# A change to a kernel

A Trainium2 kernel in Tile for eight cores. Each change is traced through the code before it is run; then its result is given, and at the end why.

## The reference

~~~python
import numpy as np
import jax
import jax.numpy as jnp
def _softmax(x, axis=-1):
    return jax.nn.softmax(x, axis=axis)
def _gelu(x):
    return jax.nn.gelu(x, approximate=True)
def _silu(x):
    return jax.nn.silu(x)
def _sigmoid(x):
    return jax.nn.sigmoid(x)
def _layernorm(x, axis=-1, eps=1e-05):
    m = jnp.mean(x, axis=axis, keepdims=True)
    v = jnp.var(x, axis=axis, keepdims=True)
    return (x - m) / jnp.sqrt(v + eps)
def _scatter_add(tgt, idx, src, axis=0):
    return tgt.at[idx].add(src)
def _segment_sum(src, seg, n):
    return jax.ops.segment_sum(src, seg, n)
kernel_name = 'mk_flamingo_gated_d1_seqx_r8_808dc8'
def setup_float32(seed: int=0):
    np.random.seed(seed)
    _w = jnp.asarray
    def _rec_inputs():
        import jax
        import jax.numpy as jnp
        _rk = jax.random.key(0)
        x = 7.22e-05 + 1 * jax.random.normal(jax.random.fold_in(_rk, 1), (2, 512, 128), jnp.float32)
        _lenS = 512 - jax.random.randint(jax.random.fold_in(_rk, 7), (2,), 0, max(1, 512 // 4) + 1, jnp.int32)
        _lenS2 = 32 - jax.random.randint(jax.random.fold_in(_rk, 8), (2,), 0, max(1, 32 // 4) + 1, jnp.int32)
        _ctx_1024P = jax.random.normal(jax.random.fold_in(_rk, 11), (2, 16, 128), jnp.float32)
        _ctx_1024c = jax.random.dirichlet(jax.random.fold_in(_rk, 511), 0.3 * jnp.ones((16,), jnp.float32), (2, 32))
        _ctx_1024t = jnp.einsum('bsk,bkd->bsd', _ctx_1024c, _ctx_1024P)
        _ctx_1024t = _ctx_1024t * jax.lax.rsqrt(jnp.mean(jnp.square(_ctx_1024t)) + 1e-12) * 0.953939
        ctx_1024 = 4.13588e-05 + 0.999923 * (_ctx_1024t + 0.3 * jax.random.normal(jax.random.fold_in(_rk, 611), (2, 32, 128), jnp.float32))
        _g = jax.random.normal(jax.random.fold_in(_rk, 9001), (2, 1), jnp.float32)
        _g = jnp.sign(_g) * jnp.maximum(jnp.abs(_g), 1.0) + (_g == 0) * 1.0
        g_xattn = _g[0]
        g_ffn = _g[1]
        return (x, ctx_1024, g_xattn, g_ffn)
    x, ctx_1024, g_xattn, g_ffn = _rec_inputs()
    def _L0_xattn_setup():
        import jax, jax.numpy as jnp
        import numpy as np
        EMBED = 128
        HEADS = 16
        HEAD_DIM = EMBED // HEADS
        key = jax.random.key(0)
        ks = jax.random.split(key, 10)
        B, N, M = (4, 256, 256)
        s = 1.0 / np.sqrt(EMBED)
        return {'xq': jax.random.normal(ks[0], (B, N, EMBED), jnp.float32), 'xk': jax.random.normal(ks[1], (B, M, EMBED), jnp.float32), 'xv': jax.random.normal(ks[2], (B, M, EMBED), jnp.float32), 'Wq': jax.random.normal(ks[3], (EMBED, EMBED), jnp.float32) * s, 'bq': jnp.zeros((EMBED,), jnp.float32), 'Wk': jax.random.normal(ks[4], (EMBED, EMBED), jnp.float32) * s, 'bk': jnp.zeros((EMBED,), jnp.float32), 'Wv': jax.random.normal(ks[5], (EMBED, EMBED), jnp.float32) * s, 'bv': jnp.zeros((EMBED,), jnp.float32), 'Wo': jax.random.normal(ks[6], (EMBED, EMBED), jnp.float32) * s}
    _L0_xattn_all = _L0_xattn_setup()
    _L0_xattn_in = {k: v for k, v in _L0_xattn_all.items() if k in ('Wq', 'bq', 'Wk', 'bk', 'Wv', 'bv', 'Wo')}
    del _L0_xattn_all
    def _L0_ffn_setup():
        import jax, jax.numpy as jnp
        import numpy as np
        HIDDEN = 128
        INTER = 512
        N_EXPERTS = 8
        TOP_K = 2
        INIT_STD = 0.02
        key = jax.random.key(0)
        ks = jax.random.split(key, 6)
        x = jax.random.normal(ks[0], (2, 128, HIDDEN), dtype=jnp.float32)
        Wg = jax.random.normal(ks[1], (N_EXPERTS, HIDDEN), dtype=jnp.float32) * INIT_STD
        W1 = jax.random.normal(ks[2], (N_EXPERTS, HIDDEN, INTER), dtype=jnp.float32) * INIT_STD
        b1 = jnp.zeros((N_EXPERTS, INTER), dtype=jnp.float32)
        W2 = jax.random.normal(ks[3], (N_EXPERTS, INTER, HIDDEN), dtype=jnp.float32) * INIT_STD
        b2 = jnp.zeros((N_EXPERTS, HIDDEN), dtype=jnp.float32)
        return {'x': x, 'Wg': Wg, 'W1': W1, 'b1': b1, 'W2': W2, 'b2': b2}
    _L0_ffn_all = _L0_ffn_setup()
    _L0_ffn_in = {k: v for k, v in _L0_ffn_all.items() if k in ('Wg', 'W1', 'b1', 'W2', 'b2')}
    del _L0_ffn_all
    return {'x': x, 'ctx_1024': ctx_1024, 'g_xattn': g_xattn, 'g_ffn': g_ffn, 'L0_xattn_Wq': _L0_xattn_in['Wq'], 'L0_xattn_bq': _L0_xattn_in['bq'], 'L0_xattn_Wk': _L0_xattn_in['Wk'], 'L0_xattn_bk': _L0_xattn_in['bk'], 'L0_xattn_Wv': _L0_xattn_in['Wv'], 'L0_xattn_bv': _L0_xattn_in['bv'], 'L0_xattn_Wo': _L0_xattn_in['Wo'], 'L0_ffn_Wg': _L0_ffn_in['Wg'], 'L0_ffn_W1': _L0_ffn_in['W1'], 'L0_ffn_b1': _L0_ffn_in['b1'], 'L0_ffn_W2': _L0_ffn_in['W2'], 'L0_ffn_b2': _L0_ffn_in['b2']}
def reference_float32(x, ctx_1024, g_xattn, g_ffn, L0_xattn_Wq, L0_xattn_bq, L0_xattn_Wk, L0_xattn_bk, L0_xattn_Wv, L0_xattn_bv, L0_xattn_Wo, L0_ffn_Wg, L0_ffn_W1, L0_ffn_b1, L0_ffn_W2, L0_ffn_b2):
    import jax
    import jax.numpy as jnp
    def _L0_xattn_ref(xq, xk, xv, Wq, bq, Wk, bk, Wv, bv, Wo):
        import jax, jax.numpy as jnp
        import numpy as np
        EMBED = 128
        HEADS = 16
        HEAD_DIM = EMBED // HEADS
        B, N, _ = xq.shape
        M = xk.shape[1]
        scale = HEAD_DIM ** (-0.5)
        q = (xq @ Wq.T + bq).reshape(B, N, HEADS, HEAD_DIM).transpose(0, 2, 1, 3)
        k = (xk @ Wk.T + bk).reshape(B, M, HEADS, HEAD_DIM).transpose(0, 2, 1, 3)
        v = (xv @ Wv.T + bv).reshape(B, M, HEADS, HEAD_DIM).transpose(0, 2, 1, 3)
        scores = jnp.einsum('bhnd,bhmd->bhnm', q, k) * scale
        weights = jax.nn.softmax(scores, axis=-1)
        out = jnp.einsum('bhnm,bhmd->bhnd', weights, v)
        out = out.transpose(0, 2, 1, 3).reshape(B, N, EMBED)
        return out @ Wo.T
    def _L0_ffn_ref(x, Wg, W1, b1, W2, b2):
        import jax, jax.numpy as jnp
        import numpy as np
        HIDDEN = 128
        INTER = 512
        N_EXPERTS = 8
        TOP_K = 2
        INIT_STD = 0.02
        orig_shape = x.shape
        xt = x.reshape(-1, HIDDEN)
        T = xt.shape[0]
        logits = xt @ Wg.T
        topk_logits, topk_idx = jax.lax.top_k(logits, TOP_K)
        w = jax.nn.softmax(topk_logits, axis=-1)
        rows = jnp.arange(T)[:, None]
        gates = jnp.zeros((T, N_EXPERTS), xt.dtype).at[rows, topk_idx].add(w)
        h = jnp.einsum('th,ehi->tei', xt, W1) + b1
        h = jax.nn.gelu(h, approximate=False)
        o = jnp.einsum('tei,eih->teh', h, W2) + b2
        y = jnp.einsum('te,teh->th', gates, o)
        return y.reshape(orig_shape)
    x = x + jnp.tanh(g_xattn[0]) * _L0_xattn_ref(_layernorm(x, axis=-1), ctx_1024, ctx_1024, L0_xattn_Wq, L0_xattn_bq, L0_xattn_Wk, L0_xattn_bk, L0_xattn_Wv, L0_xattn_bv, L0_xattn_Wo)
    x = x + jnp.tanh(g_ffn[0]) * _L0_ffn_ref(_layernorm(x, axis=-1), L0_ffn_Wg, L0_ffn_W1, L0_ffn_b1, L0_ffn_W2, L0_ffn_b2)
    return x
_drawn_inputs = setup_float32
def setup_float32(seed=0):
    import zlib
    import numpy as np
    out = dict(_drawn_inputs(seed))
    spreads = {'L0_xattn_bq': (0.0, 0.347),
     'L0_xattn_bk': (0.0, 0.8),
     'L0_xattn_bv': (0.0, 0.1),
     'L0_ffn_b1': (0.0, 0.562),
     'L0_ffn_b2': (0.0, 0.1)}
    factors = {}
    for name, (base, spread) in spreads.items():
        noise = np.random.default_rng([zlib.crc32(name.encode()), seed]).standard_normal(out[name].shape)
        drawn = base * np.exp(spread * noise) if base else spread * noise
        out[name] = jnp.asarray(drawn.astype(out[name].dtype))
    for name, factor in factors.items():
        out[name] = (out[name] * factor).astype(out[name].dtype)
    return out
def setup_inputs():
    return {k: jnp.asarray(v).astype(jnp.bfloat16) for k, v in setup_float32(0).items()}
def reference(**inputs):
    out = reference_float32(**{k: v.astype(jnp.float32) for k, v in inputs.items()})
    return jax.tree.map(lambda v: v.astype(jnp.bfloat16), out)
~~~

## The kernel

This version passes the check below.

~~~python
import numpy as np
import ml_dtypes
from concourse import mybir
import concourse.bass as bass
BF = mybir.dt.bfloat16
F32 = mybir.dt.float32
U32 = mybir.dt.uint32
ACT = mybir.ActivationFunctionType
ALU = mybir.AluOpType
AX = mybir.AxisListType
ENG = mybir.EngineType
def input_shard_spec():
    return {
        "x": (("core_a",), ("core_b", "hbm"), None),
        "ctx_1024": (("core_a",), None, None),
    }
def kernel(tc, ins, outs):
    with tc.sbuf_pool(name="sb", bufs=1) as sb, tc.psum_pool(name="ps", bufs=1) as ps:
        body(tc, ins, outs, sb, ps)
def body(tc, ins, outs, sb, ps):
    nc = tc.nc
    out = outs[0]
    x, ctx = ins["x"], ins["ctx_1024"]
    Wq, Wk, Wv, Wo = (ins["L0_xattn_" + n] for n in ("Wq", "Wk", "Wv", "Wo"))
    bq, bk, bv = (ins["L0_xattn_" + n] for n in ("bq", "bk", "bv"))
    Wg, W1, b1, W2, b2 = (ins["L0_ffn_" + n] for n in ("Wg", "W1", "b1", "W2", "b2"))
    V, A, P, T, SY = nc.vector, nc.scalar, nc.gpsimd, nc.tensor, nc.sync
    every = sb.tile([128, 1024], BF, name="every")
    with tc.manual_schedule(engines={ENG.PE, ENG.Activation, ENG.DVE, ENG.Pool, ENG.SP}):
        def S(shape, dt, name):
            return sb.tile(shape, dt, name=name)
        def bank(n, dt, name):
            return ps.tile([128, 512 if dt == F32 else 1024], dt, name=name, offset=2048 * n)
        def mm(o, l, r, start, stop):
            return T.matmul(o, l, r, start=start, stop=stop, skip_group_check=True)
        x_sb = S([128, 128], BF, "x_sb")
        ctx_sb = S([128, 128], BF, "ctx_sb")
        wk_sb, wq_sb, wv_sb, wo_sb = (S([128, 128], BF, n) for n in ("wk_sb", "wq_sb", "wv_sb", "wo_sb"))
        bkc, bvc = (S([128, 1], BF, n) for n in ("bkc", "bvc"))
        bqB = S([128, 128], BF, "bqB")
        gc = S([128, 2], BF, "gc")
        BR = S([128, 512], BF, "BR")
        wg_sb = S([128, 128], BF, "wg_sb")
        b2_sb = S([128, 128], BF, "b2_sb")
        w1_sb = S([128, 8, 512], BF, "w1_sb")
        w2_sb = S([128, 8, 4, 128], BF, "w2_sb")
        dummy = S([128, 512], BF, "dummy")
        ident = S([128, 128], BF, "ident")
        mask16 = S([128, 16], BF, "mask16")
        em = S([128, 4, 16], BF, "em")
        ones = S([128, 128], BF, "ones")
        eps = S([128, 1], F32, "eps")
        A.preload_act_table_set("natural_log_exp_and_others")
        V.memset(dummy[:], 0.0)
        V.memset(ident[:], 0.0)
        V.memset(mask16[:], 1.0)
        V.memset(em[:], 1.0)
        V.memset(eps[:], 1e-5)
        V.memset(ctx_sb[32:64, :], 0.0)
        V.memset(ctx_sb[64:128, :], 0.0)
        V.memset(BR[:], 0.0)
        V.memset(wg_sb[:], 0.0)
        V.memset(b2_sb[:], 0.0)
        V.memset(ones[:], 1.0)
        SY.dma_start(out=x_sb[:], in_=x[0])
        SY.dma_start(out=wk_sb[:], in_=Wk[:, :])
        SY.dma_start(out=wq_sb[:], in_=Wq[:, :])
        SY.dma_start(out=ctx_sb[0:32, :], in_=ctx[0])
        SY.dma_start(out=bkc[:], in_=bk[:].unsqueeze(1))
        SY.dma_start(out=bqB[:], in_=bq[:].unsqueeze(0).to_broadcast([128, 128]))
        SY.dma_start(out=wv_sb[:], in_=Wv[:, :])
        SY.dma_start(out=BR[0:8, :], in_=b1[:, :])
        SY.dma_start(out=gc[:, 0:1], in_=ins["g_xattn"][:].unsqueeze(0).to_broadcast([128, 1]))
        SY.dma_start(out=wo_sb[:], in_=Wo[:, :])
        SY.dma_start(out=bvc[:], in_=bv[:].unsqueeze(1))
        SY.dma_start(out=wg_sb[0:8, :], in_=Wg[:, :])
        SY.dma_start(out=gc[:, 1:2], in_=ins["g_ffn"][:].unsqueeze(0).to_broadcast([128, 1]))
        for e in range(0, 8, 2):
            SY.dma_start(out=w1_sb[:, e:e + 2, :], in_=W1[e:e + 2].rearrange("e h i -> h e i"))
        SY.dma_start(out=b2_sb[0:8, :], in_=b2[:, :])
        for e in range(0, 8, 2):
            SY.dma_start(out=w2_sb[:, e:e + 2], in_=W2[e:e + 2].rearrange("e (p c) h -> p e c h", c=4))
        P.affine_select(out=ident[:], in_=ident[:], compare_op=ALU.not_equal, fill=1.0, base=0,
                        pattern=[[-1, 128]], channel_multiplier=1)
        P.affine_select(out=mask16[:], in_=mask16[:], compare_op=ALU.is_ge, fill=0.0, base=0,
                        pattern=[[-8, 16]], channel_multiplier=1)
        P.affine_select(out=mask16[:], in_=mask16[:], compare_op=ALU.is_ge, fill=0.0, base=7,
                        pattern=[[8, 16]], channel_multiplier=-1)
        kmask = S([128, 16, 32], BF, "kmask")
        P.tensor_copy(kmask[:], mask16[:].unsqueeze(2).to_broadcast([128, 16, 32]))
        P.affine_select(out=em[:], in_=em[:], compare_op=ALU.is_ge, fill=0.0, base=0,
                        pattern=[[128, 4], [-32, 16]], channel_multiplier=1)
        P.affine_select(out=em[:], in_=em[:], compare_op=ALU.is_ge, fill=0.0, base=31,
                        pattern=[[-128, 4], [32, 16]], channel_multiplier=-1)
        ef = S([128, 4, 16, 8], BF, "ef")
        for j in range(4):
            P.tensor_copy(ef[:, j], em[:, j].unsqueeze(2).to_broadcast([128, 16, 8]))
        cent = S([128, 128], BF, "cent")
        P.tensor_scalar(cent[:], ident[:], -1.0 / 128, None, op0=ALU.add)
        iota = S([128, 8], F32, "iota")
        P.iota(iota[:], pattern=[[1, 8]], base=0, channel_multiplier=0, allow_small_or_imprecise_dtypes=True)
        wb = bank(5, F32, "wb")
        def warm(k, n=512):
            for _ in range(k):
                mm(wb[:, 0:n], dummy[:, 0:128], dummy[:, 0:n], True, True)
        def sel(r, n):
            return ident[:, r:r + 1].to_broadcast([128, n])
        b1v = BR[:].rearrange("e (p c) -> e p c", c=4)
        hp = {}
        hbank = (5, 6, 7, 2, 3, 0, 1, 4)
        def prefill(e):
            hp[e] = bank(hbank[e], F32, "hp%d" % e)
            for c in range(4):
                mm(hp[e][:, 128 * c:128 * c + 128], b1v[:, :, c], sel(e, 128), c == 0, False)
        warm(4)
        warm(2, 128)
        st1 = S([128, 6], F32, "st1")
        V.bn_stats(st1[:], x_sb[:])
        mv1 = S([128, 2], F32, "mv1")
        V.bn_aggr(mv1[:], st1[:])
        ln1, r1, s1 = (S([128, 1], F32, n) for n in ("ln1", "r1", "s1"))
        A.activation(ln1[:], mv1[:, 1:2], ACT.Ln, bias=eps[:])
        A.activation(r1[:], ln1[:], ACT.Exp, scale=-0.5)
        A.activation(s1[:], ln1[:], ACT.Exp, scale=0.5)
        xc = S([128, 128], BF, "xc")
        V.tensor_scalar(xc[:], x_sb[:], mv1[:, 0:1], None, op0=ALU.subtract)
        t0 = bank(0, BF, "t0")
        T.transpose(t0[:, 0:128], wk_sb[:], ident[:])
        wkT = S([128, 128], BF, "wkT")
        A.copy(wkT[:], t0[:, 0:128])
        warm(2, 128)
        t2 = bank(2, BF, "t2")
        T.transpose(t2[:, 0:128], wq_sb[:], ident[:])
        t3 = bank(1, BF, "t3")
        T.transpose(t3[:, 0:128], xc[:], ident[:])
        wqT = S([128, 128], BF, "wqT")
        A.copy(wqT[:], t2[:, 0:128])
        t1 = bank(3, BF, "t1")
        T.transpose(t1[:, 0:128], ctx_sb[:], ident[:])
        dg1 = S([128, 128], BF, "dg1")
        V.tensor_scalar(dg1[:], ident[:], r1[:], None, op0=ALU.mult)
        xcT = S([128, 128], BF, "xcT")
        V.tensor_copy(xcT[:], t3[:, 0:128])
        ctxT = S([128, 4, 32], BF, "ctxT")
        V.tensor_copy(ctxT[:], t1[:, 0:32].unsqueeze(1).to_broadcast([128, 4, 32]))
        dgs = S([128, 128], BF, "dgs")
        V.tensor_scalar(dgs[:], ident[:], s1[:], None, op0=ALU.mult)
        rb = bank(4, F32, "rb")
        mm(rb[:, 0:128], ones[:], dg1[:], True, True)
        q0 = bank(0, F32, "q0")
        mm(q0[:, 0:128], wqT[:], xcT[:], True, False)
        kt = bank(1, F32, "kt")
        mm(kt[:, 0:32], wkT[:], ctxT[:, 0], True, True)
        ktb = S([128, 32], BF, "ktb")
        A.activation(ktb[:], kt[:, 0:32], ACT.Identity, bias=bkc[:])
        mm(q0[:, 0:128], bqB[:], dgs[:], False, True)
        rbs = S([128, 128], F32, "rbs")
        V.tensor_copy(rbs[:], rb[:, 0:128])
        qT = S([128, 128], BF, "qT")
        V.tensor_tensor(qT[:], q0[:, 0:128], rbs[:], op=ALU.mult)
        KB = S([128, 16, 32], BF, "KB")
        for i in range(2):
            V.tensor_tensor(KB[:, 8 * i:8 * i + 8], ktb[:].unsqueeze(1).to_broadcast([128, 8, 32]),
                            kmask[:, 8 * i:8 * i + 8], op=ALU.mult)
        KBf = KB[:].rearrange("p h m -> p (h m)")
        xtp = bank(7, BF, "xtp")
        T.transpose(xtp[:, 0:128], x_sb[:], ident[:])
        t5 = bank(5, BF, "t5")
        T.transpose(t5[:, 0:128], wv_sb[:], ident[:])
        wvT = S([128, 128], BF, "wvT")
        A.copy(wvT[:], t5[:, 0:128])
        sA, sB = bank(2, F32, "sA"), bank(3, F32, "sB")
        sTA, sTB = bank(1, F32, "sTA"), bank(4, F32, "sTB")
        nm = S([128, 16], BF, "nm")
        nmx = S([128, 16, 32], BF, "nmx")
        nmxf = nmx[:].rearrange("p h m -> p (h m)")
        pT = S([128, 512], BF, "pT")
        for i, s in enumerate((sA, sB)):
            mm(s[:, 0:256], qT[:], KBf[:, 256 * i:256 * i + 256], True, True)
            V.tensor_reduce(nm[:, 8 * i:8 * i + 8], s[:, 0:256].rearrange("p (h m) -> p h m", h=8), AX.X, ALU.max,
                            negate=True)
            A.copy(nmx[:, 8 * i:8 * i + 8], nm[:, 8 * i:8 * i + 8].unsqueeze(2).to_broadcast([128, 8, 32]))
        for i, s in enumerate((sTA, sTB)):
            for j in range(2):
                k = 256 * i + 128 * j
                mm(s[:, 128 * j:128 * j + 128], KBf[:, k:k + 128], qT[:], j == 0, False)
        v4 = bank(6, F32, "v4")
        mm(v4[:, 0:128], ctxT[:].rearrange("p j m -> p (j m)"), wvT[:], True, True)
        wop = bank(5, F32, "wop")
        mm(wop[:, 0:128], wo_sb[:], cent[:], True, True)
        mm(wop[:, 128:256], wo_sb[:], ident[:], False, True)
        for i, s in enumerate((sTA, sTB)):
            for j in range(2):
                k = 256 * i + 128 * j
                mm(s[:, 128 * j:128 * j + 128], nmxf[:, k:k + 128], ident[:], False, j == 1)
            A.activation(pT[:, 256 * i:256 * i + 256], s[:, 0:256], ACT.Exp, scale=8 ** -0.5)
        tg = S([128, 2], F32, "tg")
        A.activation(tg[:], gc[:], ACT.Exp, scale=2.0)
        v4b = S([128, 128], BF, "v4b")
        V.tensor_copy(v4b[:], v4[:, 0:128])
        VB = S([128, 4, 128], BF, "VB")
        V.tensor_tensor(VB[:], v4b[:].unsqueeze(1).to_broadcast([128, 4, 128]),
                        ef[:].rearrange("p j h d -> p j (h d)"), op=ALU.mult)
        xT = S([128, 128], BF, "xT")
        V.tensor_copy(xT[:], xtp[:, 0:128])
        V.tensor_scalar(tg[:], tg[:], 1e30, 1.0, op0=ALU.min, op1=ALU.add)
        V.reciprocal(tg[:], tg[:])
        V.tensor_scalar(tg[:], tg[:], -2.0, 1.0, op0=ALU.mult, op1=ALU.add)
        woT = S([128, 256], BF, "woT")
        V.tensor_scalar(woT[:], wop[:, 0:256], tg[:, 0:1], None, op0=ALU.mult)
        hg = S([128, 2], F32, "hg")
        V.tensor_scalar(hg[:, 0:1], tg[:, 1:2], 0.5, None, op0=ALU.mult)
        V.tensor_scalar(hg[:, 1:2], tg[:, 1:2], -0.5, None, op0=ALU.mult)
        prefill(1)
        smp, otp = bank(2, F32, "smp"), bank(3, F32, "otp")
        for j in range(4):
            mm(smp[:, 0:128], ef[:, j].rearrange("p h d -> p (h d)"), pT[:, 128 * j:128 * j + 128], j == 0, j == 3)
        for j in range(4):
            mm(otp[:, 0:128], VB[:, j], pT[:, 128 * j:128 * j + 128], j == 0, j == 3)
        lsm = S([128, 128], F32, "lsm")
        A.activation(lsm[:], smp[:, 0:128], ACT.Ln)
        rsm = S([128, 128], F32, "rsm")
        A.activation(rsm[:], lsm[:], ACT.Exp, scale=-1.0)
        bvb = bvc[:].to_broadcast([128, 128])
        x2c, x2r = bank(0, F32, "x2c"), bank(1, F32, "x2r")
        mm(x2c[:, 0:128], xT[:], cent[:], True, False)
        mm(x2r[:, 0:128], xT[:], ident[:], True, False)
        mm(x2c[:, 0:128], bvb, woT[:, 0:128], False, False)
        mm(x2r[:, 0:128], bvb, woT[:, 128:256], False, False)
        T.transpose(xtp[:, 128:256], wg_sb[:], ident[:])
        wgT = S([128, 8], BF, "wgT")
        V.tensor_copy(wgT[:], xtp[:, 128:136])
        prefill(0)
        oT = S([128, 128], BF, "oT")
        V.tensor_tensor(oT[:], otp[:, 0:128], rsm[:], op=ALU.mult)
        mm(x2c[:, 0:128], oT[:], woT[:, 0:128], False, True)
        mm(x2r[:, 0:128], oT[:], woT[:, 128:256], False, True)
        sq = S([128, 128], F32, "sq")
        ss = S([128, 1], F32, "ss")
        A.activation(sq[:], x2c[:, 0:128], ACT.Square, accum_out=ss[:])
        x2s = S([128, 128], F32, "x2s")
        V.tensor_copy(x2s[:], x2r[:, 0:128])
        ln2 = S([128, 1], F32, "ln2")
        r2 = S([128, 1], F32, "r2")
        A.activation(ln2[:], ss[:], ACT.Ln, scale=1.0 / 128, bias=eps[:])
        A.activation(r2[:], ln2[:], ACT.Exp, scale=-0.5)
        A.preload_act_table_set("gelu_and_others")
        prefill(2)
        prefill(3)
        prefill(4)
        prefill(6)
        xm = S([128, 128], BF, "xm")
        V.tensor_scalar(xm[:], x2c[:, 0:128], r2[:], None, op0=ALU.mult)
        xmp = bank(4, BF, "xmp")
        T.transpose(xmp[:, 0:128], xm[:], ident[:])
        xmT = S([128, 128], BF, "xmT")
        V.tensor_copy(xmT[:], xmp[:, 0:128])
        prefill(5)
        hT = {}
        def up(e):
            w1v = w1_sb[:, e, :].rearrange("k (p c) -> k p c", c=4)
            for c in range(4):
                mm(hp[e][:, 128 * c:128 * c + 128], w1v[:, :, c], xmT[:], False, c == 3)
            hT[e] = S([128, 512], BF, "hT%d" % e)
            A.activation(hT[e][:], hp[e][:], ACT.Gelu)
        acc = {0: x2s, 1: None}
        mine = S([128, 128], BF, "mine")
        def down(e):
            o = bank(hbank[e if e < 7 else 0], F32, "o%d" % e)[:, 0:128]
            mm(o, sel(e, 128), b2_sb[:], True, False)
            for c in range(4):
                mm(o, hT[e][:, 128 * c:128 * c + 128], w2_sb[:, e, c], False, c == 3)
            if e == 1:
                na = S([128, 128], F32, "acc1")
                V.tensor_scalar(na[:], o, G[:, 1:2], None, op0=ALU.mult)
                acc[1] = na
                return
            if e == 6:
                na = S([128, 128], F32, "acc_s")
                V.tensor_tensor(na[:], acc[0][:], acc[1][:], op=ALU.add)
                acc[0] = acc[1] = na
            na = mine if e == 7 else S([128, 128], F32, "acc%d" % e)
            V.scalar_tensor_tensor(na[:], o, G[:, e:e + 1], acc[e % 2][:], op0=ALU.mult, op1=ALU.add)
            acc[e % 2] = na
            if e == 6:
                acc[1] = na
        up(0)
        lgp = bank(4, F32, "lgp")
        mm(lgp[:, 0:8], xmT[:], wgT[:], True, True)
        lg = S([128, 8], F32, "lg")
        V.tensor_copy(lg[:], lgp[:, 0:8])
        top = S([128, 8], F32, "top")
        V.max(top[:], lg[:])
        dl = S([128, 1], F32, "dl")
        V.tensor_tensor(dl[:], top[:, 0:1], top[:, 1:2], op=ALU.subtract)
        up(1)
        th = S([128, 1], F32, "th")
        A.activation(th[:], dl[:], ACT.Tanh, scale=0.5)
        idx = S([128, 8], U32, "idx")
        V.max_index(idx[:], top[:], lg[:])
        idf = S([128, 2], F32, "idf")
        V.tensor_copy(idf[:], idx[:, 0:2])
        wab = S([128, 2], F32, "wab")
        V.tensor_scalar(wab[:, 0:1], th[:], hg[:, 0:1], hg[:, 0:1], op0=ALU.mult, op1=ALU.add)
        V.tensor_scalar(wab[:, 1:2], th[:], hg[:, 1:2], hg[:, 0:1], op0=ALU.mult, op1=ALU.add)
        g1 = S([128, 8], F32, "g1")
        V.tensor_scalar(g1[:], iota[:], idf[:, 0:1], wab[:, 0:1], op0=ALU.is_equal, op1=ALU.mult)
        g2 = S([128, 8], F32, "g2")
        V.tensor_scalar(g2[:], iota[:], idf[:, 1:2], wab[:, 1:2], op0=ALU.is_equal, op1=ALU.mult)
        G = S([128, 8], F32, "G")
        V.tensor_tensor(G[:], g1[:], g2[:], op=ALU.add)
        up(2)
        up(3)
        up(4)
        prefill(7)
        up(5)
        down(0)
        up(6)
        down(1)
        up(7)
        for e in range(2, 8):
            down(e)
    with tc.collective(replica_groups=[list(range(8))], shared_outs=[every[:]], sems=1) as cc:
        (recv,) = cc.sems
        n = cc.remote_dma_broadcast_einops(every[:], mine[:], remote_sem=recv,
                                           repeat="R (a b) f -> S (R a) (b f)", sizes={"b": 8})
        cc.wait_inc(recv, n, acquire=[every[:]])
    of = out[:, :, :].flatten().rearrange("(p f) -> p f", p=128)
    nc.sync.dma_start(out=of, in_=every[:])
~~~

## The check

Each version is built for the chip and then run in the instruction-level simulator with its race detector on. The run must end, and the outputs must be finite and agree with the reference within bounds. A version can fail by a data race, a semaphore race, a deadlock, NaN or inf, wrong values, a read of memory that it has not written, or a refusal by the build. The simulator fills memory that was never written with NaN and refuses most reads of bytes that still belong to an earlier tile. Tile gives a tile its slot at its first write; tiles of one tag take their slots in the order in which the code first writes them, while other ready work may be reordered; a deadlock over slots is found when the kernel is built.

## Change 1, to the kernel above

~~~diff
--- before.py
+++ after.py
@@ -2,6 +2,7 @@
 import ml_dtypes
 from concourse import mybir
 import concourse.bass as bass
+from concourse.libnrt import PhysicalAddress, get_dma_mask_from_physical, logical_to_physical_core_id
 BF = mybir.dt.bfloat16
 F32 = mybir.dt.float32
 U32 = mybir.dt.uint32
@@ -25,7 +26,7 @@
     bq, bk, bv = (ins["L0_xattn_" + n] for n in ("bq", "bk", "bv"))
     Wg, W1, b1, W2, b2 = (ins["L0_ffn_" + n] for n in ("Wg", "W1", "b1", "W2", "b2"))
     V, A, P, T, SY = nc.vector, nc.scalar, nc.gpsimd, nc.tensor, nc.sync
-    every = sb.tile([128, 1024], BF, name="every")
+    gat = nc.dram_tensor("gat", [1024, 128], BF)
     with tc.manual_schedule(engines={ENG.PE, ENG.Activation, ENG.DVE, ENG.Pool, ENG.SP}):
         def S(shape, dt, name):
             return sb.tile(shape, dt, name=name)
@@ -320,10 +321,19 @@
         up(7)
         for e in range(2, 8):
             down(e)
-    with tc.collective(replica_groups=[list(range(8))], shared_outs=[every[:]], sems=1) as cc:
+    of = out[:, :, :].flatten().rearrange("(p f) -> p f", p=128)
+    lg2ph = [[logical_to_physical_core_id(k, node, trn_type="TRN2") for k in range(128)] for node in range(4)]
+    with tc.collective(replica_groups=[list(range(8))], shared_outs=[gat[:, :]], sems=1) as cc:
         (recv,) = cc.sems
-        n = cc.remote_dma_broadcast_einops(every[:], mine[:], remote_sem=recv,
-                                           repeat="R (a b) f -> S (R a) (b f)", sizes={"b": 8})
-        cc.wait_inc(recv, n, acquire=[every[:]])
-    of = out[:, :, :].flatten().rearrange("(p f) -> p f", p=128)
-    nc.sync.dma_start(out=of, in_=every[:])
+        for arm in tc.SwitchCoreId([ENG.Pool, ENG.SP]):
+            rank = arm.logical % 8
+            dst = lg2ph[arm.node_id_4][arm.logical - rank]
+            pa = PhysicalAddress.from_phys(dst)
+            mask = get_dma_mask_from_physical(arm.pa.phys, dst)
+            cc.remote_dma(gat[rank * 128:rank * 128 + 128, :], mine[:], remote_sem=recv, pid=pa.pnc,
+                          routing_id=pa.rid, dma_engine_mask=mask)
+            if rank == 0:
+                n = sum(bin(get_dma_mask_from_physical(lg2ph[arm.node_id_4][arm.logical + r], dst)).count("1")
+                        for r in range(8))
+                cc.wait_inc(recv, n, acquire=[gat[:, :]])
+                nc.sync.dma_start(out=of, in_=gat[:, :].flatten().rearrange("(p f) -> p f", p=128))
~~~

### Trace

1. Hunks in order.
 - Import: adds `PhysicalAddress`, `get_dma_mask_from_physical` and `logical_to_physical_core_id`.
 - Allocation: the SBUF tile `every` [128, 1024] bf16 is removed (2048 bytes per partition freed), and the DRAM tensor `gat` [1024, 128] bf16 is added.
 - Tail: `of` moves above the collective and a table `lg2ph` [4][128] is built. `shared_outs` becomes `gat[:, :]`. The broadcast becomes one `cc.remote_dma` per core, inside `tc.SwitchCoreId([ENG.Pool, ENG.SP])`. The wait on `recv` and the store to `out` move under `if rank == 0`.
 - No PSUM bank or compute instruction changes.

2. Does anything still name `every`? Its uses were `shared_outs=[every[:]]`, the broadcast destination, `acquire=[every[:]]` and `in_=every[:]`. The diff removes all four with the declaration. SBUF only shrinks, so no space sum is needed.

3. Is `mine` complete before it is sent? `mine` is written only by `down(7)`: `na = mine if e == 7`, through `V.scalar_tensor_tensor(na[:], o, G[:, e:e + 1], acc[e % 2][:], ...)`. At e = 6 both `acc` entries are set to the same tile, so e = 7 adds onto the full sum. All 128 by 128 elements are written by that one Vector instruction. The send names `mine[:]`, so the dependency is on a tile Tile tracks, as in the removed broadcast. The manual schedule block has closed by then.

4. Layout, old against new. The old pattern `R (a b) f -> S (R a) (b f)` with b = 8 splits 128 tokens into a = 16 and b = 8. Token t of rank R lands at partition 16R + t // 8, column 128 * (t % 8) + f. Its flat index is 1024 * (16R + t // 8) + 128 * (t % 8) + f = 16384R + 128t + f.
 The new write is `gat[rank * 128:rank * 128 + 128, :]`, so token t is row 128R + t and its flat index is 128 * (128R + t) + f = 16384R + 128t + f. The two are equal.
 Trips: R = 0 fills rows 0 to 127, R = 3 fills 384 to 511, R = 7 fills 896 to 1023. Together they cover 1024 rows with no overlap, so there is no write-write conflict and no hole.

5. Shapes of the final copy. `gat[:, :].flatten().rearrange("(p f) -> p f", p=128)` is 131072 elements as [128, 1024]. `of` is the same view of `out` (2 * 512 * 128 = 131072). Both sides are bf16, so this DMA on `nc.sync` does not cast, and DRAM to DRAM is a plain copy; the Trainium skill's DMA page ties casts to the GpSimd queue but not plain copies. The source of the send is [128, 128] in SBUF with partitions in dim 0, and its destination has 128 rows of 256 bytes. Rows under 512 bytes cost speed, not correctness.

6. Destination. `rank = arm.logical % 8`, and `arm.logical - rank` is the base of the group of eight. For logical 0 to 7 this is 0 in every arm; for logical 13 it would be 8. Indices stay below 128. All arms of a group therefore address one core, the one whose rank is 0, and `arm.logical + r` in the count enumerates that core's eight senders. The `+ r` is evaluated only where rank == 0, so r = 7 gives base + 7, inside the table.

7. Semaphore count. Each sender raises `recv` on the destination under `dma_engine_mask=mask`, with mask = `get_dma_mask_from_physical(arm.pa.phys, dst)`. The receiver sums the popcount of `get_dma_mask_from_physical(lg2ph[...][arm.logical + r], dst)` for r in 0..7. This is the same function with the same pair, provided `arm.pa.phys` equals the table entry for that logical core; the names say so, though the helpers' bodies are left out.
 Would the amount be one per engine in the mask? The Trainium skill's DMA page says each participating engine's last descriptor is an ordered +1, landing after that engine's data. Summing engines matches this. The builder of `remote_dma` is not printed.

8. Can different increments satisfy the wait early? The wait is for the total over all eight senders, and each sender sends once. The sum is reached only when the last increment has arrived, so partial progress by some senders cannot stand in for another's. `recv` has no other wait and no second use, so no intermediate value is read. Ranks 1 to 7 receive nothing, and their arms have no `cc.wait_inc`.

9. Order of the read of `gat`. `cc.wait_inc(recv, n, acquire=[gat[:, :]])` precedes the SP copy, and the copy reads the same tensor, so the acquire gives it a dependency. Issue order across Pool and SP alone would not suffice, but the dependency is named. Both engines are in `SwitchCoreId([ENG.Pool, ENG.SP])`, which covers an SP copy and, if the send sits on Pool, the send. No engine outside the list is named in the arm.

10. Could a sender write `gat` before the receiver is ready? `gat` has no earlier access on any core, so a remote write cannot overtake a local one, and it is declared in `shared_outs`. Each byte is written by exactly one sender before the only read.

11. Deadlock. Rank 0 also sends to itself, and the send precedes the wait in the arm, so its own share is issued before it waits. The data of the other seven sends depend only on local compute. No cycle appears.

12. Remote writes and transposes. The Trainium skill warns against crossbar DMA transposes together with remote writes. All transposes here are `T.transpose` on the TensorEngine, so the rule is not touched.

13. Outputs on ranks 1 to 7. Before, every core executed `dma_start(out=of, ...)`; now only rank 0 does. If the check reads `out` on each core, seven of them hold unwritten memory and NaN would appear. The printed lines have no output shard spec and do not say which core's output is compared. The design sends everything to the group's first core, which is consistent with only that core's output counting, but no printed line settles it.

14. Weighing. Layout, count, ordering and destination all agree. Two things remain open: the unwritten `out` on seven cores, which would show as NaN, and an increment amount that differs from the popcount, which would hang if it is smaller. The riskiest new access is rank 0's read of `gat`, closed by `cc.wait_inc(recv, n, acquire=[gat[:, :]])` with the summed count. The forecast is a pass.

Verdict before the run: it passes the check (chance of passing: 68 in 100).

### Result

The version passed the check.

## Why change 1 passed

A near version produced NaN or inf:

~~~text
concourse.bass_interp.WorkerFailure: Worker process crashed during simulation: 2 (exit code 1), 5 (exit code 1), 7 (exit code 1)
Worker 2 raised bass_rust.NonfiniteError: gat has 131072 nan elements, 100%
(The other workers' errors are in this exception's `raised`, and on stderr.)
~~~

From that version to this one:

~~~diff
--- before.py
+++ after.py
@@ -322,8 +322,9 @@
         for e in range(2, 8):
             down(e)
+    of = out[:, :, :].flatten().rearrange("(p f) -> p f", p=128)
     lg2ph = [[logical_to_physical_core_id(k, node, trn_type="TRN2") for k in range(128)] for node in range(4)]
     with tc.collective(replica_groups=[list(range(8))], shared_outs=[gat[:, :]], sems=1) as cc:
         (recv,) = cc.sems
-        for arm in tc.SwitchCoreId([ENG.Pool]):
+        for arm in tc.SwitchCoreId([ENG.Pool, ENG.SP]):
             rank = arm.logical % 8
             dst = lg2ph[arm.node_id_4][arm.logical - rank]
@@ -336,4 +337,3 @@
                         for r in range(8))
                 cc.wait_inc(recv, n, acquire=[gat[:, :]])
-    of = out[:, :, :].flatten().rearrange("(p f) -> p f", p=128)
-    nc.sync.dma_start(out=of, in_=gat[:, :].flatten().rearrange("(p f) -> p f", p=128))
+                nc.sync.dma_start(out=of, in_=gat[:, :].flatten().rearrange("(p f) -> p f", p=128))
~~~

Every core pushes its `mine` to one destination, `dst = lg2ph[arm.node_id_4][arm.logical - rank]`, so only the rank 0 core's `gat` is ever written. The easiest place to break is the copy out of `gat`, which must run on that core alone and after all eight pushes.

Both conditions are met. The `nc.sync.dma_start` stands under `if rank == 0:` inside the arm, with `ENG.SP` added to the switch. It reads the tensor named in `acquire=[gat[:, :]]`, and `cc.wait_inc` makes a later read of an acquired buffer in the same arm wait for that arm's count, so it waits for `n`. The pushes fill rows 128 × rank to 128 × rank + 127, which is 1024 rows with no overlap, and flat index 16384R + 128t + f equals the old layout.

The near version kept that copy after the collective, so every core ran it. On a core of rank 1 to 7, `gat` received nothing, yet the join after the arms pads an arm that announced less up to the largest count, so the copy was not held. Worker 2's message fits: `gat has 131072 nan elements, 100%`, where 1024 × 128 = 131072, the whole tensor. Workers 5 and 7 crashed too, likely for the same reason. The deciding rule comes from the code's single destination and from the simulator's NaN in unwritten memory.

On a chip. No chip run of this version is shown, and a pass in the simulator leaves that open.

The trace in hindsight. The forecast was right. Step 9 decided it for rank 0, but it did not say that the placement under `if rank == 0:` keeps the other seven cores from reading a `gat` nobody wrote; step 8 came near with "Ranks 1 to 7 receive nothing".

Step 8, "`recv` has no other wait", is false: the end of a Tile kernel also waits for every announced count. Step 11, "its own share is issued before it waits", does not follow from the order in the arm: `cc.wait_inc` executes nothing by default, and only the later copy on SP waits, which does not hold the send; that is why no deadlock arises.

Steps 7 and 13 rested on left-out helper bodies and on which core's `out` is compared. The pass settles both for this run: the summed mask popcounts are met, and an unwritten `out` on ranks 1 to 7 is not a failure.

To carry over. When a broadcast to all cores becomes a gather to one core, check that every read of the gathered buffer stands in the receiving core's arm and after the `acquire`, since the other cores' copies of that buffer are never written.
